# A change to a kernel

A Trainium2 kernel in raw Bass. Each change is traced through the code before it is run; then its result is given, and at the end why.

## The inputs

The reference program's inputs, by name, type and shape:

~~~text
L0_attn_x: float32 [4, 512, 256]
L0_attn_W_K: float32 [16, 128, 256]
L0_attn_W_Q: float32 [16, 128, 256]
L0_attn_W_V: float32 [16, 128, 256]
L0_attn_W_O: float32 [256, 2048]
L0_ffn_down_w: float32 [256, 128]
L0_ffn_down_b: float32 [128]
L0_ffn_up_w: float32 [128, 256]
L0_ffn_up_b: float32 [256]
L0_ffn_router_w: float32 [256, 8]
L0_ffn_router_b: float32 [8]
L0_ffn_shared_w1: float32 [128, 128]
L0_ffn_shared_b1: float32 [128]
L0_ffn_shared_w2: float32 [128, 128]
L0_ffn_shared_b2: float32 [128]
L0_ffn_core_w: float32 [256, 256]
L0_ffn_core_b: float32 [256]
L0_ffn_e0_w1: float32 [128, 128]
L0_ffn_e0_b1: float32 [128]
L0_ffn_e0_w2: float32 [128, 128]
L0_ffn_e0_b2: float32 [128]
L0_ffn_e1_w1: float32 [128, 256]
L0_ffn_e1_b1: float32 [256]
L0_ffn_e1_w2: float32 [256, 128]
L0_ffn_e1_b2: float32 [128]
L0_ffn_e2_w1: float32 [128, 384]
L0_ffn_e2_b1: float32 [384]
L0_ffn_e2_w2: float32 [384, 128]
L0_ffn_e2_b2: float32 [128]
L0_ffn_e3_w1: float32 [128, 512]
L0_ffn_e3_b1: float32 [512]
L0_ffn_e3_w2: float32 [512, 128]
L0_ffn_e3_b2: float32 [128]
L0_ffn_e4_w1: float32 [128, 128]
L0_ffn_e4_b1: float32 [128]
L0_ffn_e4_w2: float32 [128, 128]
L0_ffn_e4_b2: float32 [128]
L0_ffn_e5_w1: float32 [128, 256]
L0_ffn_e5_b1: float32 [256]
L0_ffn_e5_w2: float32 [256, 128]
L0_ffn_e5_b2: float32 [128]
L0_ffn_e6_w1: float32 [128, 384]
L0_ffn_e6_b1: float32 [384]
L0_ffn_e6_w2: float32 [384, 128]
L0_ffn_e6_b2: float32 [128]
L0_ffn_e7_w1: float32 [128, 512]
L0_ffn_e7_b1: float32 [512]
L0_ffn_e7_w2: float32 [512, 128]
L0_ffn_e7_b2: float32 [128]
L0_c: float32 [4, 256]
L0_wmod: float32 [256, 1536]
~~~

## The kernel

This version passes the check below. Parts that the changes do not touch are left out, as marked.

~~~python
from contextlib import ExitStack
import concourse.bass as bass
from concourse import mybir
F32 = mybir.dt.float32
F32R = mybir.dt.float32r
U32 = mybir.dt.uint32
ALU = mybir.AluOpType
ACT = mybir.ActivationFunctionType
AX = mybir.AxisListType
B, S, D, H, DH = 4, 512, 256, 16, 128
NU = B * H
NG = 4
HID = [128, 256, 384, 512, 128, 256, 384, 512]
NC = sum(HID) // 128
ORDER = [3, 2, 0, 1, 4, 5, 6, 7]
PLACE = [n for n, e in enumerate(ORDER) for _ in range(HID[e] // 128)]
LAG = 4
FIRST_ACC = 6
ONE_PIECE = range(13, 55)
EULER = 2.718281828459045
WARM = 60, 16, 12
INV = 1.0 / float(DH) ** 0.5
BIG = 3.0e38
F_W1, F_DOWN, F_CORE, F_SH1, F_SH2, F_UP, F_RT = 0, 2560, 2816, 3328, 3456, 3584, 3840
F_END = 3856
W2_END = NC * 128
C_ID, C_MASK, C_EXM, C_IOTA, C_COST, C_RB, C_ONE, C_END = 0, 128, 640, 800, 808, 816, 824, 832
B_DOWN, B_SH1, B_B1, B_SH2, B_END = 0, 1, 2, 22, 23
P_OFF = [0, 128, 384, 768]
S_AT = [(1, 0), (2, 256), (1, 128), (0, 0)]
S_ORDER = [(1, [0, 2]), (0, [3]), (2, [1])]
T_BLK = [(0, 4), (4, 3), (8, 2), (7, 1)]
def unit(u):
    return u // 16, (u % 16) // 4, u % 4
def attention_plan():
    pre, post = {}, {}
    fill = {}
    def put(where, i, *events):
        where.setdefault(i, []).extend(events)
    put(post, 0, ("ms",))
    for b in (1, 2, 3):
        i = (0, 2, 5)[b - 1]
        if b == 1:
            put(pre, i, ("h", b, 0))
            put(post, i, ("h", b, 1))
            continue
        fill[i] = [[("st", b, 0)], [("st", b, 1)], [("st", b, 2)], [("st", b, 3)]]
        fill[i + 1] = [[("nm", b, 0)], [("nm", b, 1)]]
        put(post, i + 1, ("h", b, 0))
        put(post, i + 2, ("h", b, 1))
    for n in range(4, 16):
        put(pre, 16 * (n // 4 - 1) + 5 + 2 * (n % 4), ("wh", n))
    for n in range(16, 20):
        put(pre, 34 + n, ("wh", n))
    for b in range(2):
        fill[54 + 4 * b] = [[("st", B + b, k)] for k in range(4)]
        fill[55 + 4 * b] = [[("nm", B + b, 0)], [("nm", B + b, 1)]]
        put(post, 55 + 4 * b, ("h2", b, 0))
        put(post, 56 + 4 * b, ("h2", b, 1))
    put(post, 60, ("wh", 20))
    plan = [("mod0",)] + [("st", 0, k) for k in range(4)] + [
        ("silu",), ("nb", 0), ("nm", 0, 0), ("nm", 0, 1), ("mod",), ("wh", 0), ("ld", 2),
        ("h", 0, 0), ("h", 0, 1), ("wh", 1), ("ld", 3),
        ("q", 0), ("st", 1, 0), ("st", 1, 1), ("k", 0), ("wh", 2), ("ld", 4), ("S", 0), ("st", 1, 2), ("st", 1, 3),
        ("q", 1), ("ri", 0), ("k", 1), ("norm", 0), ("nb", 1), ("ty", 0), ("nm", 1, 0), ("nm", 1, 1), ("v", 0, 0),
        ("mg",), ("tr", 0), ("S", 1), ("q", 2), ("ri", 1), ("k", 2), ("norm", 1), ("ty", 1), ("pt", 0), ("mh",), ("v", 0, 1),
        ("wh", 3), ("tr", 1)]
    loads = {0: [5]}
    for i, events in pre.items():
        for ev in events:
            if ev[0] == "wh":
                loads.setdefault(i + 1, []).append(ev[1] + 2)
    for i in range(NU - 3):
        steps = list(fill.get(i, []))
        def add(*events):
            for ev in events:
                plan.append(ev)
                if steps and ev[0] in ("S", "q", "wo", "z", "v"):
                    plan.extend(steps.pop(0))
        add(("S", i + 2), ("q", i + 3), ("ri", i + 2), ("k", i + 3), ("norm", i + 2))
        if i >= 2:
            add(("wo", i // 2 - 1, i % 2))
        add(("ty", i + 2), ("v", i // 2 + 1, i % 2), ("pt", i + 1))
        add(*pre.get(i, []))
        add(("z", i), ("tr", i + 2))
        plan += [("ld", n) for n in loads.get(i, [])]
        plan += [ev for group in steps for ev in group]
        plan += post.get(i, [])
    u = NU - 1
    plan += [("S", u), ("wo", u // 2 - 2, 1), ("v", u // 2, 1), ("ex", u), ("ri", u), ("r", 0), ("rs", 0, 1),
             ("rs", 0, 2), ("pt", u - 1), ("ra",), ("wx", u // 2 - 2, 1), ("b1",)] + [("rs", 0, k) for k in range(3, 10)] + [
             ("dn", 0), ("z", u - 2)]
    return plan + [("norm", u), ("ty", u), ("tr", u), ("z", u - 1), ("ld", 22)]
def ffn_plan():
    last = NU // 2 - 1
    at = {}
    def put(t, j, *events):
        at.setdefault((t, j), []).extend(events)
    def router(b, steps, weights):
        first, exps, rest = steps
        put(*first, ("r", b))
        put(first[0], first[1] + 1, ("rs", b, 1), ("rs", b, 2))
        for c in range(4):
            put(exps[0], exps[1] + c, ("rp", b, c))
        for k, j in enumerate(rest[1], 3):
            put(rest[0], j, ("rs", b, k))
        put(*weights, ("wt", b))
    put(0, 0, ("rs", 0, 10), ("rs", 0, 11), ("rs", 0, 12))
    put(0, 1, ("wo", last - 1, 0), ("rs", 0, 13), ("rs", 0, 14))
    put(0, 2, ("wo", last - 1, 1), ("wh", 21))
    put(0, 3, ("pt", NU - 1))
    put(0, 4, ("wx", last - 1, 1), ("wh", 22))
    put(0, 6, ("wt", 0), ("wl", 0), ("wl", 1), ("wl", 2), ("d0", 0))
    put(0, 7, ("z", NU - 1), ("st", 6, 0), ("st", 6, 1), ("d0", 1))
    put(0, 8, ("wo", last, 0), ("st", 6, 2), ("st", 6, 3), ("d0", 2))
    put(0, 9, ("wo", last, 1), ("wl", 3), ("nb", 6))
    put(0, 10, ("nm", 6, 0))
    put(0, 11, ("dn", 1), ("nm", 6, 1))
    put(0, 12, ("h2", 2, 0))
    put(0, 14, ("h2", 2, 1), ("st", 7, 0))
    put(0, 15, ("st", 7, 1), ("st", 7, 2))
    put(0, 16, ("st", 7, 3), ("dta", 0))
    put(0, 17, ("nb", 7), ("dta", 1))
    put(0, 18, ("nm", 7, 0), ("dta", 2))
    put(0, 19, ("nm", 7, 1))
    put(0, 20, ("dt",))
    router(1, ((0, 5), (0, 6), (0, (11, 11, 11, 12, 12, 14, 14, 15, 15, 15, 16, 16))), (0, 19))
    put(1, 1, ("h2", 3, 0))
    put(1, 3, ("D", 1))
    put(1, 4, ("h2", 3, 1))
    put(1, 5, ("D", 0), ("hs", 0, 0))
    put(1, 7, ("gx", 0, 0), ("hs", 0, 1))
    put(1, 9, ("gx", 0, 1))
    router(2, ((1, 6), (1, 8), (1, (14, 14, 14, 15, 15, 16, 16, 17, 17, 17, 18, 18))), (2, 0))
    router(3, ((2, 4), (2, 5), (2, (11, 11, 11, 12, 12, 14, 14, 15, 15, 15, 16, 16))), (2, 19))
    for t in range(1, B):
        first = t == 1
        put(t, 0, ("xb", t - 1))
        if not first:
            put(t, 3, ("D", t))
        put(t, 7 if first else 6, ("o", t - 1))
        put(t, 12 if first else 8, ("up", t - 1, 0))
        put(t, 14 if first else 9, ("up", t - 1, 1))
        put(t, 11 if first else 9, ("hs", t, 0))
        put(t, 15 if first else 11, ("gx", t, 0), ("hs", t, 1))
        put(t, 18 if first else 14, ("gx", t, 1))
# ... lines 147 to 151 left out
    for n in range(chunks + LAG + 1):
        m = n - LAG
        if 0 <= m < chunks and EXP_OF(m) != EXP_OF(m + 1) and EXP_OF(m) != (0, 1) or m == FIRST_ACC:
            t, e = EXP_OF(m) if m != FIRST_ACC else (0, 1)
            plan.append(("acc", t, e))
# ... lines 157 to 162 left out
        if LAG <= n < chunks + LAG:
            plan.append(("w2", m))
        plan += at.get(divmod(n, NC + 1), [])
    plan += [("ug", B - 1, 0), ("ug", B - 1, 1), ("o", B - 1), ("up", B - 1, 0), ("up", B - 1, 1)]
    return plan
def EXP_OF(n):
    t, j = divmod(n, NC + 1)
    return t, (0 if j == 0 else 1 + PLACE[j - 1])
MISC = {"h": True, "q": True, "k": True, "v": True, "z": True, "wo": False, "h2": True, "r": False,
        "dn": True, "up": False, "wt": False, "D": False, "mg": False, "ms": False, "dt": False}
BY_V = (0, 1, 21, 22)
ACT_NM = ((0, 1), (1, 0), (1, 1), (6, 0), (6, 1), (7, 0), (7, 1))
NB_AT = {0: 1, 1: 2, 6: 3, 7: 4}
OWN = [("acc", B - 1, 8)]
def build(nc, x, ct, wmod, wat, wfa, wfb, cst, bcol, b2, ub, cb, out, scr, scw):
    attention = attention_plan()
    plan = attention + ffn_plan()
    use, rd, last_of, bank_no, used_before = {}, {}, {}, {}, {}
    for n, ev in enumerate(plan):
        if ev[0] in MISC:
            use[ev] = len(use)
            free = range(5 if n < len(attention) else 2)
            bank_no[ev] = min(free, key=lambda k: use[last_of[k]] if k in last_of else -1)
            used_before[ev] = last_of.get(bank_no[ev])
            last_of[bank_no[ev]] = ev
            if MISC[ev[0]]:
# ... lines 189 to 196 left out
    with ExitStack() as ctx:
        def sb(name, cols, dt=F32, parts=128):
            return ctx.enter_context(nc.sbuf_tensor(name, [parts, cols], dt))
        def sem(name):
            return ctx.enter_context(nc.semaphore(name))
        hh, hl = sb("hh", 4096, F32R), sb("hl", 4096, F32R)
        W = [sb("W0", 8192, F32R), sb("W1", 8192, F32R)]
        X = sb("X", 4096)
# ... lines 205 to 216 left out
        sm = sb("sm", 4)
        nb = sb("nb", 4)
        ri = sb("ri", 4)
        wg = sb("wg", 128)
        rt = sb("rt", 256)
# ... lines 222 to 228 left out
        with ExitStack() as att:
            def sa(name, cols, dt=F32):
                return att.enter_context(nc.sbuf_tensor(name, [128, cols], dt))
            qk = sa("qk", 2048, F32R)
            PB = sa("PB", 1280)
# ... lines 234 to 247 left out
        PS = [ctx.enter_context(nc.psum_tensor(f"S{n}", [128, 512], F32)) for n in range(3)]
        PT = [ctx.enter_context(nc.psum_tensor(f"T{n}", [128, 512], F32)) for n in range(2)]
        M = [ctx.enter_context(nc.psum_tensor(f"M{n}", [128, 512], F32)) for n in range(3)]
        HID_AT = PS + M[2:]
        ident = cc[:, C_ID:C_ID + 128]
        Yt = gab[:, 1024:2304]
        mask = cc[:, C_MASK:C_MASK + 512]
        s_x = [sem(f"s_x{b}") for b in range(B)]
        s_xh, s_nb = sem("s_xh"), sem("s_nb")
# ... lines 257 to 260 left out
        mf, mh, me = sem("mf"), sem("mh"), sem("me")
        s_S, s_M, s_E, s_ty = (sem(n) for n in ("s_S", "s_M", "s_E", "s_ty"))
        s_pt = [sem("s_pt0"), sem("s_pt1")]
        s_ph, s_pl, s_pv = sem("s_ph"), sem("s_pl"), sem("s_pv")
# ... lines 265 to 280 left out
        def bank(ev):
            return (M + PT)[bank_no[ev]]
        def hi_done(eng, n):
            eng.wait_ge(s_w1, 1) if n == 1 else eng.wait_ge(s_wh, n + (n == 0))
        def lo_done(eng, n):
            if n in BY_V:
                eng.wait_ge(s_wd, 1 + BY_V.index(n))
            else:
                eng.wait_ge(s_wl, n - 1)
        def hT(b, k):
            s = slice(b * 1024 + k * 512, b * 1024 + k * 512 + 512)
            return hh[:, s], hl[:, s]
        def hTc(b, k, c):
            s = slice(b * 1024 + k * 512 + c * 128, b * 1024 + k * 512 + c * 128 + 128)
            return hh[:, s], hl[:, s]
        def wt(slot, at, n):
            return W[slot][:, at:at + n], W[slot][:, 4096 + at:4096 + at + n]
        def v_at(p, c2):
            s = slice(512 * c2, 512 + 256 * c2)
            return vh[p % 2][:, s], vl[p % 2][:, s]
        def z_half(u, c2):
            e = u % 2
            return 2 * e + c2 if u // 2 % 2 == 0 else e + 2 * c2
        def zs(u):
            if u == NU - 2:
                both = ur[:, 1024:2048].rearrange("p (s a n) -> p s a n", s=2, a=2)
                return both[:, :, 0], both[:, :, 1]
            n, m = z_half(u, 0), z_half(u, 1)
            both = zt[:].rearrange("p (s a n) -> p s a n", s=4, a=2)[:, n:m + 1:m - n]
            return both[:, :, 0], both[:, :, 1]
        def zc(u, c2, c):
            if u == NU - 2:
                o = 1024 + c2 * 512 + 128 * c
                return ur[:, o:o + 128], ur[:, o + 256:o + 384]
            o = z_half(u, c2) * 512 + 128 * c
            return zt[:, o:o + 128], zt[:, o + 256:o + 384]
        def P_blocks(i, j0, n):
            a = P_OFF[i] + 128 * j0
            return PB[:, a:a + 128 * n].rearrange("p (j s c) -> p j c s", s=32, c=4)
        def Y_blocks(k, n):
            return Yt.rearrange("p (c k r) -> p k c r", c=4, k=10)[:, k:k + 3 * n - 2:3]
        def pt_part(t, c):
            return t[:].rearrange("p (b n) -> p b n", b=4)[:, :, 0:224] if c == 0 else \
                t[:].rearrange("p (b n) -> p b n", b=4)[:, :, 256:320]
        def pt_block(t, j):
            k, n = T_BLK[j]
            return t[:].rearrange("p (b k r) -> p k b r", b=4, k=10)[:, k:k + n]
        def u_at(t):
            o = (t % 2) * 1024
            return ur[:, o:o + 512], ur[:, o + 512:o + 1024]
        def gx_at(t, k):
            o = (t % 2) * 1024 + k * 512
            return gxh[:, o:o + 512], gxl[:, o:o + 512]
        def acc_at(t):
            return stage[:, 1024 + (t % 2) * 512:1536 + (t % 2) * 512]
        first_block = {"q": rt[:, 0:128], "k": rt[:, 128:256]}
        def Gs(n):
            k = (n + 2) % 5
            if k == 4:
                return G4h[:], G4l[:]
            return Gr[:, k * 1024:k * 1024 + 512], Gr[:, k * 1024 + 512:k * 1024 + 1024]
        def wb_at(i):
            o = (i % 4 > 1) * 512
            return (gab if i % 4 in (0, 3) else tmp)[:, o:o + 512]
        def wT(t):
            return rows_r[0:96, (t % 2) * 512:512 + (t % 2) * 512]
        def wF(t):
            return fb[0:8, 0:512]
        def xn_at(ev):
            return stage[:, 0:1024] if ev[:2] in (("h2", 2), ("h2", 3)) else tmp[:]
        def lane(pair, a, n):
            return pair[0][:, a:a + n], pair[1][:, a:a + n]
        def piece(n):
            if n < 16:
                return wat[n // 4][:, (n % 4) * 1024:(n % 4) * 1024 + 1024], (n // 4) % 2, (n % 4) * 1024, 1024
            if n < 20:
                a = (n - 16) * 1024
                w = min(1024, F_END - a)
                return wfa[:, a:a + w], 0, a, w
            a = (n - 20) * 1024
            w = min(1024, W2_END - a)
            return wfb[:, a:a + w], 1, a, w
        def piece_after(n):
            if n < 8:
                return None
            if n < 20:
                return ("wo", 8 * (n // 4) - 9, 1)
            return (("q", NU - 1), ("k", NU - 1), ("v", NU // 2 - 1, 1))[n - 20]
        tmp_read = [use[("h", b, 1)] + 1 for b in range(B)] + [use[("h2", b, 1)] + 1 for b in range(B)]
        block = ctx.enter_context(nc.Block())
        @block.sync
        def _(sp):
            def load(n):
                src, _, _, w = piece(n)
                sp.dma_start(stage[:, (n % 2) * 1024:(n % 2) * 1024 + w], src).then_inc(s_st[n % 2], 16)
            def load_x(b):
                sp.dma_start(X[:, b * 1024:b * 1024 + 1024], x[:, b * 1024:b * 1024 + 1024]).then_inc(s_x[b], 16)
# ... lines 378 to 386 left out
            for ev in plan:
# ... lines 388 to 399 left out
                elif ev[0] == "wl":
                    i = ev[1]
                    sp.wait_ge(s_ws[i // 8], 16)
                    if i in (0, 3):
                        sp.wait_ge(me, use[("wo", NU // 2 - 5 + 4 * (i == 3), 1)] + 1)
                    elif i < 3:
                        sp.wait_ge(mf, use[("h2", 1, 1)] + 1)
                    else:
                        sp.wait_ge(s_ac, acc_no[divmod(i - 4, 8)[0], (i - 4) % 8 + 1] + 1)
                    row = i // 8 * 8 + ORDER[i % 8]
                    sp.dma_start(wb_at(i), scw[row:row + 1, :].broadcast_to([128, 512])).then_inc(s_wb[i % 4], 16)
                elif ev[0] == "tr":
                    u = ev[1]
                    sp.wait_ge(s_ty, u + 1)
                    if u >= 2:
                        sp.wait_ge(mf, use[("z", u - 2)] + 1)
                    for b in range(4):
                        src = Yt[32 * b:32 * b + 32, :].rearrange("p (c n) -> p c n", c=4)
                        sp.dma_start(ptl[u % 2][:, 320 * b:320 * b + 320].bitcast(F32), src).then_inc(s_pt[u % 2], 16)
                elif ev == ("z", NU - 1):
                    sp.wait_ge(s_gd, 32)
                    sp.wait_ge(s_pt[1], 64 * (NU // 2))
                    flat = scr[1].rearrange("(o b) n -> o (b n)", o=1)
                    sp.dma_start(gab[:, 1024:2048], flat.broadcast_to([128, 1024])).then_inc(s_gb, 16)
                elif ev[0] == "up" and (ev[2] == 1 or ev[1] == B - 1):
                    _, t, c = ev
                    sp.wait_ge(s_fin, 2 * t + c + 1)
# ... lines 427 to 430 left out
        def _(pool):
# ... lines 432 to 440 left out
            for ev in plan:
# ... lines 442 to 465 left out
                if ev[0] == "acc" and ev[2] > 0 and ev not in OWN:
# ... lines 467 to 470 left out
                    pool.tensor_tensor(acc_at(t), acc_at(t), prod[:, (i % 2) * 512:(i % 2) * 512 + 512],
                                       ALU.add).then_inc(s_pa, 1)
                if ev[0] == "rp" or ev[0] == "rs" and ev[2] == 9:
                    pool.wait_ge(s_rt, 15 * ev[1] + (3 if ev[0] == "rp" else 10))
                    if ev[0] == "rp":
# ... lines 476 to 478 left out
                    pool.tensor_tensor(dst, ebase[:, 0:w], src, ALU.pow).then_inc(s_le, 1)
                if ev == ("wh", 1):
                    _, slot, a, w = piece(1)
                    pool.wait_ge(s_st[1], 16)
                    pool.tensor_copy(wt(slot, a, w)[0], stage[:, 1024:2048]).then_inc(s_w1, 1)
                if ev[0] == "wh" and ev[1] not in BY_V:
                    n = ev[1]
                    _, slot, a, w = piece(n)
                    hi, lo = wt(slot, a, w)
                    hi_done(pool, n)
                    pool.tensor_tensor(lo, stage[:, (n % 2) * 1024:(n % 2) * 1024 + w], hi.bitcast(F32),
                                       ALU.subtract).then_inc(s_wl, 1)
                if ev[0] == "wx" or ev[0] == "wo" and ("wx",) + ev[1:] not in plan:
                    _, p, c2 = ev
                    a = unit(2 * p)[1] * 1024 + c2 * 512
                    pool.wait_ge(me, use[("wo", p, c2)] + 1)
                    if p:
                        pool.wait_ge(s_y, 2 * p + c2 - 1)
                    pool.tensor_tensor(X[:, a:a + 512], X[:, a:a + 512], fb[:, c2 * 512:c2 * 512 + 512],
                                       ALU.add).then_inc(s_y, 1)
                if ev[0] in ("q", "k") and ev[1] in ONE_PIECE:
                    o = (ev[0] == "k") * 1024
                    pool.wait_ge(me, use[ev] + 1)
                    pool.tensor_tensor(first_block[ev[0]], qk[:, o:o + 128].bitcast(F32), qk[:, o + 512:o + 640].bitcast(F32),
                                       ALU.add).then_inc(s_q0, 1)
                if ev[0] == "pt":
                    u = ev[1]
                    hi, lo = pth[u % 2], ptl[u % 2]
                    for c in range(0 if u == NU - 2 else 2):
                        pool.wait_ge(s_ph, 2 * u + c + 1)
                        pool.tensor_tensor(pt_part(lo, c), pt_part(lo, c).bitcast(F32), pt_part(hi, c).bitcast(F32),
                                           ALU.subtract).then_inc(s_pl, 1)
                if ev[0] == "hs":
                    _, t, k = ev
                    pool.wait_ge(me, use[("h2", t, 1)] + 1)
                    pool.wait_ge(mf, use[("h2", 3, 1)] + 1)
                    a, l = hT(t, k)
                    pool.wait_ge(s_xg, 2 * t + k)
                    pool.tensor_tensor(stage[:, 0:512], a.bitcast(F32), l.bitcast(F32), ALU.add).then_inc(s_hs, 1)
                if ev[0] == "xb":
                    t = ev[1]
                    g = gab[:, 1024 + t * 256:1280 + t * 256]
                    if t:
                        pool.wait_ge(s_xb, 2 * t)
                    pool.wait_ge(s_xn, 2 * (B + t) + 2)
                    pool.wait_ge(s_gb, 16)
                    pool.tensor_tensor(gob[:], oub[:], g, ALU.mult).then_inc(s_xb, 1)
                    pool.wait_ge(s_xb, 2 * t + 1)
                    y = X[:, t * 1024:t * 1024 + 1024].rearrange("p (a n) -> p a n", a=4)
                    gg = gob[:].rearrange("p (a n) -> p a n", a=1)
                    pool.tensor_tensor(y, y, gg.broadcast_to([128, 4, 256]), ALU.add).then_inc(s_xb, 1)
                if ev[0] == "up" and ev[1] < B - 1:
                    _, t, c = ev
                    y = X[:, t * 1024 + c * 512:t * 1024 + c * 512 + 512]
                    pool.wait_ge(s_xb, 2 * t + 2)
                    pool.wait_ge(me, use[ev] + 1)
                    pool.tensor_tensor(y, y, fb[:, c * 512:c * 512 + 512], ALU.add).then_inc(s_fin, 1)
        @block.scalar
        def _(act):
            act.dma_start(sil[:, 0:8], ct).then_inc(s_ct, 16)
            def exps(u, ns):
                for n in ns:
                    bk, chunks = S_ORDER[n]
                    act.wait_ge(s_M, 3 * u + n + 1)
                    if u > 0 and n == 0:
                        act.wait_ge(s_ty, u)
                    for i in chunks:
                        w = 128 * (i + 1)
                        a = S_AT[i][1]
                        ins = act.activation(PB[:, P_OFF[i]:P_OFF[i] + w], PS[bk][:, a:a + w], ACT.Exp,
                                             bias=nb[:, i:i + 1], scale=-1.0, accum_out=sm[:, i:i + 1])
                    ins.then_inc(s_E, 1)
            for ev in plan:
                kind = ev[0]
                if kind == "mod0":
                    act.wait_ge(s_ct, 16)
                    act.activation(sil[:, 8:16], sil[:, 0:8], ACT.Exp, scale=-1.0).then_inc(s_sil, 1)
                elif kind == "b1":
                    act.wait_ge(s_bc, 16)
                    act.activation(g0[:, 0:20], bc[:, B_B1:B_B1 + 20], ACT.Gelu).then_inc(s_g0, 1)
                elif kind == "wh" and ev[1] != 1:
                    n = ev[1]
                    _, slot, a, w = piece(n)
                    act.wait_ge(s_st[n % 2], 16 * (n // 2 + 1))
                    if piece_after(n):
                        act.wait_ge(mf, use[piece_after(n)] + 1)
                    act.copy(wt(slot, a, w)[0], stage[:, (n % 2) * 1024:(n % 2) * 1024 + w]).then_inc(s_wh, 1)
                elif kind == "nm" and ev[1:] in ACT_NM:
                    _, n, k = ev
                    b = n % B
                    dst = stage if n >= 6 else tmp
                    act.wait_ge(s_nb, NB_AT[n])
                    if n == 6:
                        act.wait_ge(s_wd, 1 + BY_V.index(22))
                    elif n and k == 0:
                        act.wait_ge(mf, tmp_read[n - 1])
                    for c in (2 * k, 2 * k + 1):
                        s = slice(b * 1024 + 256 * c, b * 1024 + 256 * c + 256)
                        ins = act.activation(dst[:, 256 * c:256 * c + 256], X[:, s], ACT.Identity,
                                             bias=rs[:, 8 + c:9 + c], scale=rs[:, 4 + c:5 + c])
                    ins.then_inc(s_xn, 1)
                elif kind in ("h", "h2"):
                    _, b, k = ev
                    o = 0 if kind == "h" else 16
                    act.wait_ge(mf, use[ev] + 1)
                    if use[ev] == 0:
                        act.wait_ge(s_mc, 1)
                    bias = modt[:, o + 4 * k + b:o + 4 * k + b + 1]
                    scale = modt[:, o + 8 + 4 * k + b:o + 9 + 4 * k + b]
                    act.activation(hT(b, k)[0], bank(ev)[:], ACT.Identity, bias=bias, scale=scale).then_inc(mh, 1)
                    act.activation(bank(ev)[:], bank(ev)[:], ACT.Identity, bias=bias, scale=scale).then_inc(s_v, 1)
                elif kind == "norm":
                    u = ev[1]
                    act.wait_ge(s_ri, u + 1)
                    for i in (1, 0, 2, 3):
                        p = PB[:, P_OFF[i]:P_OFF[i] + 128 * (i + 1)]
                        act.activation(p, p, ACT.Copy, scale=ri[:, i:i + 1]).then_inc(s_P3, 1)
                elif kind in ("q", "k", "v", "z"):
                    act.wait_ge(mf, use[ev] + 1)
                    if kind == "q":
                        dst = qk[:, 0:512]
                    elif kind == "k":
                        dst = qk[:, 1024:1536]
                    elif kind == "v":
                        dst = v_at(ev[1], ev[2])[0]
                    else:
                        dst = zs(ev[1])[0]
                    src = bank(ev)[:].rearrange("p (s n) -> p s n", s=2) if kind == "z" else bank(ev)[:]
                    if kind == "v" and ev[2] == 1:
                        act.copy(v3[ev[1] % 2][:], bank(ev)[:, 256:512])
                        src = bank(ev)[:, 0:256]
                    act.copy(dst, src).then_inc(mh, 1)
                    if kind == "q" and ev[1] >= 2:
                        exps(ev[1] - 1, [1, 2])
                elif kind == "ex" or kind == "S" and ev[1] < NU - 1:
                    u = ev[1]
                    exps(u, [0] if 1 <= u < NU - 1 else [0, 1, 2])
                elif kind == "ra":
                    act.wait_ge(s_rt, 3)
                    act.activation(rt[:, 64:96], rt[:, 32:64], ACT.Exp).then_inc(s_ra, 1)
                elif kind == "pt":
                    u = ev[1]
                    act.wait_ge(s_pt[u % 2], 64 * (u // 2 + 1))
                    for c in range(2):
                        act.copy(pt_part(pth[u % 2], c), pt_part(ptl[u % 2], c).bitcast(F32)).then_inc(s_ph, 1)
                elif kind == "dn":
                    t = ev[1]
                    act.wait_ge(mf, use[ev] + 1)
                    if t:
                        act.wait_ge(me, use[("dn", t - 1)] + 1)
                    act.activation(u_at(t)[0], bank(ev)[:], ACT.Gelu,
                                   bias=bc[:, B_DOWN:B_DOWN + 1]).then_inc(mh, 1)
                    act.activation(bank(ev)[:], bank(ev)[:], ACT.Gelu,
                                   bias=bc[:, B_DOWN:B_DOWN + 1]).then_inc(s_v, 1)
                elif kind == "gx":
                    _, t, k = ev
                    act.wait_ge(s_xl, 2 * t + k)
                    if t >= 2:
                        act.wait_ge(mf, use[("up", t - 2, 1)] + 1)
                    act.wait_ge(s_hs, 2 * t + k + 1)
                    act.activation(stage[:, 512:1024], stage[:, 0:512], ACT.Gelu).then_inc(s_v, 1)
                    act.activation(gx_at(t, k)[0], stage[:, 0:512], ACT.Gelu).then_inc(s_xg, 1)
                elif kind == "w1":
                    n = ev[1]
                    t, j = divmod(n, NC + 1)
                    bias = bc[:, B_SH1:B_SH1 + 1] if j == 0 else bc[:, B_B1 + j - 1:B_B1 + j]
                    if n == 3:
                        act.wait_ge(s_ty, NU)
                    act.wait_ge(s_f1, n + 1)
                    act.activation(Gs(n)[0], HID_AT[n % 4][:], ACT.Gelu, bias=bias).then_inc(s_gh, 1)
                    act.activation(HID_AT[n % 4][:], HID_AT[n % 4][:], ACT.Gelu, bias=bias).then_inc(s_v, 1)
        @block.tensor
        def _(pe):
            def mm3(o, lhs, rhs, start, stop, **kw):
                pe.matmul(o, lhs[0], rhs[0], start=start, stop=False, **kw)
                pe.matmul(o, lhs[0], rhs[1], start=False, stop=False, **kw)
                return pe.matmul(o, lhs[1], rhs[0], start=False, stop=stop, **kw)
            pe.wait_ge(s_z, 1)
            def warm(n):
                for _ in range(n):
                    pe.matmul(PT[0][:, 0:128], Dz[:], Dz[:], start=True, stop=True)
            warm(WARM[0])
            ln_no = 0
            for ev in plan:
                kind = ev[0]
                if kind in MISC:
                    m = use[ev]
                    o = bank(ev)
                    if used_before[ev] and kind != "dt":
                        pe.wait_ge(me, use[used_before[ev]] + 1)
                if kind == "mod":
                    pe.wait_ge(s_wm, 16)
                    pe.wait_ge(s_sil, 2)
                    wm = PB[:, 0:1024].rearrange("p (k n) -> p k n", k=2)
                    sl = sil[:, 16:24].rearrange("p (k n) -> p k n", k=2)
                    for n in range(4):
                        for k in range(2):
                            ins = pe.matmul(PS[0][:, 4 * n:4 * n + 4], wm[:, k, 128 * n:128 * n + 128], sl[:, k, :],
                                            start=(k == 0), stop=(k == 1))
                    ins.then_inc(s_mod, 1)
# ... lines 679 to 685 left out
                elif kind == "ms":
# ... lines 687 to 690 left out
                    ins.then_inc(mf, 1)
                elif kind in ("h", "h2"):
                    _, b, k = ev
                    if k == 0:
# ... lines 695 to 725 left out
                elif kind == "S":
# ... lines 727 to 733 left out
                    kk = (qk[:, 1024:1536], qk[:, 1536:2048])
                    for n, (bk, chunks) in enumerate(S_ORDER):
                        if u > 0:
                            pe.wait_ge(s_E, 3 * u - 3 + n + 1)
                        for i in chunks:
                            a, w = S_AT[i][1], 128 * (i + 1)
                            if i == 0 and u in ONE_PIECE:
                                pe.matmul(PS[bk][:, a:a + w], first_block["q"], first_block["k"], start=True, stop=True)
                            else:
                                ins = mm3(PS[bk][:, a:a + w], lane(q, 128 * i, 128), lane(kk, 0, w), True, True)
                        ins.then_inc(s_S, 1)
                elif kind == "z":
# ... lines 746 to 749 left out
                    for c in range(2):
                        if u == NU - 2:
                            pe.wait_ge(s_pv, c + 1)
                        else:
                            pe.wait_ge(s_pl, 2 * u + 1 + c - 2 * (u > NU - 2))
                        if c == 1:
                            pe.matmul(o[:, 384:512], v3[e][:, va:va + 128], pt_block(ptl[u % 2], 3).bitcast(F32),
# ... lines 757 to 773 left out
                elif kind == "r":
                    b = ev[1]
                    lo_done(pe, 19)
                    pe.wait_ge(me, use[("h2", b, 1)] + 1)
                    both = W[0][:].rearrange("p (a n) -> p a n", a=2)
                    for c in range(4):
# ... lines 780 to 785 left out
                elif kind == "dn":
                    t = ev[1]
                    lo_done(pe, 19)
                    pe.wait_ge(me, use[("h2", t, 1)] + 1)
                    for k in range(2):
                        ins = mm3(o[:], wt(0, F_DOWN + 128 * k, 128), hT(t, k), k == 0, k == 1)
                    ins.then_inc(mf, 1)
                elif kind == "w1":
# ... lines 794 to 801 left out
                    else:
                        pe.wait_ge(s_E, 3 * NU)
                    a = F_SH1 if j == 0 else F_W1 + 128 * (j - 1)
                    mm3(HID_AT[n % 4][:], wt(0, a, 128), u_at(t), True, True).then_inc(s_f1, 1)
                elif kind == "w2":
                    n = ev[1]
                    t, j = divmod(n, NC + 1)
                    X_ = acc_no[EXP_OF(n)]
# ... lines 810 to 819 left out
                elif kind == "dta":
                    o = bank(("dt",))
                    if ev[1] == 0:
                        lo_done(pe, 22)
                        pe.wait_ge(s_gz, 1)
                        pe.wait_ge(me, use[used_before[("dt",)]] + 1)
                    for c in range(7 * ev[1], min(NC, 7 * ev[1] + 7)):
                        both = W[1][:].rearrange("p (a n) -> p a n", a=2)[:, :, 128 * c:128 * c + 128]
                        ins = pe.matmul(o[0:16, 0:256].rearrange("p (a n) -> p a n", a=2), g0z[:, 16 * c:16 * c + 16], both,
# ... lines 829 to 856 left out
                elif kind == "up":
                    _, t, c2 = ev
                    pe.wait_ge(s_xl, 2 * t + 2)
                    for c in range(2):
# ... lines 861 to 864 left out
                        pe.wait_ge(s_oc, t + 1 + (c2 if t == B - 1 else 0))
                        ins = mm3(oo, lane((oh, ol), 128 * cx, 128), wt(0, F_UP, 256), False, c == 1 or t < B - 1)
                    ins.then_inc(mf, 1)
        @block.vector
        def _(v):
            chain = [0]
            s_l = ctx.enter_context(nc.semaphore("s_l"))
            def link(ins):
                chain[0] += 1
                ins.then_inc(s_l, 1)
                v.wait_ge(s_l, chain[0])
            def bcast(ap, shape):
                return ap.broadcast_to(shape)
            def per(ap):
                return bcast(ap.rearrange("p (a n) -> p a n", n=1), [128, 4, 8])
# ... lines 880 to 939 left out
            def silu():
                v.wait_ge(s_ct, 16)
                v.wait_ge(s_sil, 1)
                link(v.tensor_scalar(sil[:, 16:24], sil[:, 8:16], 1.0, None, ALU.add))
                link(v.reciprocal(sil[:, 16:24], sil[:, 16:24]))
                v.tensor_tensor(sil[:, 16:24], sil[:, 16:24], sil[:, 0:8], ALU.mult).then_inc(s_sil, 1)
            xv = 0
            for ev in plan:
# ... lines 948 to 950 left out
                elif kind == "mod":
                    v.wait_ge(s_mod, 1)
                    v.tensor_copy(modt[:, 0:8], PS[0][:, 0:8])
                    v.tensor_scalar(modt[:, 8:16], PS[0][:, 8:16], 1.0, None, ALU.add).then_inc(s_mc, 1)
                elif kind == "mg":
                    v.wait_ge(s_b, 48)
# ... lines 957 to 961 left out
                elif kind == "ms":
                    v.wait_ge(mf, use[ev] + 1)
                    v.tensor_copy(modt[:, 16:24], bank(ev)[:, 0:8])
                    v.tensor_scalar(modt[:, 24:32], bank(ev)[:, 8:16], 1.0, None, ALU.add).then_inc(me, 1)
                elif kind == "wh" and ev[1] in BY_V:
                    n = ev[1]
                    _, slot, a, w = piece(n)
# ... lines 969 to 974 left out
                elif kind == "st":
# ... lines 976 to 985 left out
                        v.wait_ge(s_xh, 16)
                    if k < 2:
                        for c in (2 * k, 2 * k + 1):
                            ins = v.bn_stats(mv[:, 8 + 6 * c:14 + 6 * c], X[:, b * 1024 + 256 * c:b * 1024 + 256 * c + 256])
                        ins.then_inc(s_st_, 1)
                    elif k == 2:
                        v.wait_ge(s_st_, 3 * n + 2)
                        for c in range(4):
                            ins = v.bn_aggr(mv[:, 2 * c:2 * c + 2], mv[:, 8 + 6 * c:14 + 6 * c])
                        ins.then_inc(s_st_, 1)
                    else:
                        v.wait_ge(s_st_, 3 * n + 3)
                        v.tensor_scalar(rs[:, 0:4], mv[:, 1:8:2], 1e-5, None, ALU.add).then_inc(s_ve, 1)
                elif kind == "nb":
                    n = ev[1]
                    v.wait_ge(s_r0, n + 1)
                    v.scalar_tensor_tensor(out=rs[:, 8:12], in0=mv[:, 0:8:2], scalar=-1.0, in1=rs[:, 4:8],
                                           op0=ALU.mult, op1=ALU.mult).then_inc(s_nb, 1)
                elif kind == "nm" and ev[1:] not in ACT_NM:
                    _, n, k = ev
                    b = n % B
                    dst = tmp[:]
                    if n:
                        v.wait_ge(mf, tmp_read[n - 1])
                    v.wait_ge(s_r0, n + 1)
                    for c in (2 * k, 2 * k + 1):
                        ins = v.tensor_scalar(dst[:, 256 * c:256 * c + 256],
                                              X[:, b * 1024 + 256 * c:b * 1024 + 256 * c + 256],
                                              mv[:, 2 * c:2 * c + 1], rs[:, 4 + c:5 + c], ALU.subtract, ALU.mult)
                    ins.then_inc(s_xn, 1)
                elif kind in ("h", "h2"):
                    _, b, k = ev
                    hi, lo = hT(b, k)
                    xv += 1
                    v.wait_ge(mh, rd[ev] + 1)
                    v.wait_ge(s_v, xv)
                    v.tensor_tensor(lo, bank(ev)[:], hi.bitcast(F32), ALU.subtract).then_inc(me, 1)
                elif kind in ("q", "k", "v", "z"):
                    v.wait_ge(mh, rd[ev] + 1)
                    if kind == "q":
                        hi, lo = qk[:, 0:512], qk[:, 512:1024]
                    elif kind == "k":
                        hi, lo = qk[:, 1024:1536], qk[:, 1536:2048]
                    elif kind == "v":
                        hi, lo = v_at(ev[1], ev[2])
                    else:
                        hi, lo = zs(ev[1])
                    src = bank(ev)[:].rearrange("p (s n) -> p s n", s=2) if kind == "z" else bank(ev)[:]
                    if kind == "v" and ev[2] == 1:
                        src = bank(ev)[:, 0:256]
                    v.tensor_tensor(lo, src, hi.bitcast(F32), ALU.subtract).then_inc(me, 1)
                elif kind == "S":
                    u = ev[1]
                    if u > 0:
                        v.wait_ge(s_E, 3 * u)
                    else:
                        v.wait_ge(s_c, 16)
                    for n, (bk, chunks) in enumerate(S_ORDER):
                        v.wait_ge(s_S, 3 * u + n + 1)
                        for i in chunks:
                            a, w = S_AT[i][1], 128 * (i + 1)
                            ins = v.tensor_tensor_reduce(PS[bk][:, a:a + w], PS[bk][:, a:a + w],
                                                         mask[:, 512 - w:512], -INV, BIG, ALU.add, ALU.min,
                                                         nb[:, i:i + 1])
                        ins.then_inc(s_M, 1)
                elif kind == "ri":
                    u = ev[1]
                    v.wait_ge(s_E, 3 * u + 3)
                    if u:
                        v.wait_ge(s_P3, 4 * u)
                    v.reciprocal(ri[:], sm[:]).then_inc(s_ri, 1)
                elif kind == "ty":
                    u = ev[1]
                    if u:
                        v.wait_ge(s_pt[(u - 1) % 2], 64 * ((u - 1) // 2 + 1))
                    for n, i in enumerate((1, 0, 2)):
                        v.wait_ge(s_P3, 4 * u + n + 1)
                        v.transpose(Y_blocks(i, i + 1), P_blocks(i, 0, i + 1))
                    v.wait_ge(s_P3, 4 * u + 4)
                    v.transpose(Y_blocks(3, 3), P_blocks(3, 0, 3))
                    v.transpose(Y_blocks(7, 1), P_blocks(3, 3, 1)).then_inc(s_ty, 1)
                elif ev == ("pt", NU - 2):
                    for c in range(2):
                        v.wait_ge(s_ph, 2 * NU - 3 + c)
                        v.tensor_tensor(pt_part(ptl[0], c), pt_part(ptl[0], c).bitcast(F32),
                                        pt_part(pth[0], c).bitcast(F32), ALU.subtract).then_inc(s_pv, 1)
                elif kind == "wo":
                    _, p, c2 = ev
                    b = unit(2 * p)[1]
                    v.wait_ge(mf, use[ev] + 1)
                    if p:
                        v.wait_ge(s_y, 2 * p + c2 - 1)
                    if p == 0:
                        v.wait_ge(s_g, 16)
                    if p == NU // 2 - 1:
                        v.wait_ge(s_ws[0], 16)
                    ga = gab[:, b * 256:b * 256 + 256].rearrange("p (a n) -> p a n", a=1)
                    v.tensor_tensor(fb[:, c2 * 512:c2 * 512 + 512].rearrange("p (a n) -> p a n", a=2),
                                    bank(ev)[:].rearrange("p (a n) -> p a n", a=2), bcast(ga, [128, 2, 256]),
                                    ALU.mult).then_inc(me, 1)
                elif kind in ("r", "rs"):
                    b, k = ev[1], (0 if kind == "r" else ev[2])
                    if (b, k) == (0, 10):
                        v.tensor_scalar(wgw[:, 0:384], cc[:, 0:384], 0.0, None, ALU.mult)
                        v.tensor_scalar(Dm[:], cc[0:96, 0:128], 0.0, None, ALU.mult)
                        link(v.tensor_copy(wgw[:, 384:512], ident))
                    if k:
                        v.wait_ge(s_rt, 15 * b + k)
                    router(ev, b, k).then_inc(s_rt, 1)
                elif kind == "d0":
                    k = ev[1]
                    gz = g0[:, 20:180].rearrange("p (a n) -> p a n", n=8)
                    z3 = g0z[:].rearrange("p (a n) -> p a n", n=16)
                    if k == 0:
                        v.wait_ge(s_g0, 1)
                        a = g0[:, 0:20].rearrange("p (a n) -> p a n", n=1)
                        ex = cc[:, C_EXM:C_EXM + 160].rearrange("p (a n) -> p a n", n=8)
                        v.tensor_tensor(gz, ex, bcast(a, [128, 20, 8]), ALU.mult).then_inc(s_d0, 1)
                    elif k == 1:
                        v.wait_ge(s_d0, 1)
                        v.tensor_copy(z3[:, :, 0:8], gz).then_inc(s_d0, 1)
                    else:
                        v.wait_ge(s_d0, 2)
                        v.tensor_tensor(z3[:, :, 8:16], gz, z3[:, :, 0:8].bitcast(F32), ALU.subtract).then_inc(s_gz, 1)
                elif kind == "dta" and ev[1] == 2:
                    o = bank(("dt",))
# ... lines 1112 to 1121 left out
                elif kind == "wt":
                    v.wait_ge(mf, use[ev] + 1)
                    if ev[1] == 0:
                        v.wait_ge(s_y, 2 * (NU // 2 - 2) + 1)
                    else:
                        v.wait_ge(s_ws[ev[1] - 1], 16)
# ... lines 1128 to 1226 left out
def kernel(**inputs):
# ... lines 1228 to 1230 left out
    A = {k: np.asarray(v) for k, v in inputs.items()}
    f = "L0_ffn_"
    def rowsplit(w):
        k = w.shape[0] // 128
        return w.reshape(k, 128, -1).transpose(1, 0, 2).reshape(128, -1)
    def perhead(w):
        return w.reshape(4, 4, 128, 2, 128).transpose(0, 4, 3, 1, 2).reshape(4, 128, 1024)
# ... lines 1238 to 1255 left out
    cst[32:48, C_ONE:C_ONE + 8] = np.tile(np.eye(8), (2, 1))
# ... lines 1257 to 1259 left out
    ins = {
        "x": rowsplit(A["L0_attn_x"].reshape(2048, 256)),
        "ct": rowsplit(np.ascontiguousarray(A["L0_c"].T)),
        "wmod": np.concatenate([rowsplit(wm[:, 0:512]), rowsplit(wm[:, 512:])], 1),
        "wat": wat, "wfa": wfa, "wfb": wfb, "cst": cst, "bcol": bcol, "b2": b2,
        "ub": A[f + "up_b"][None], "cb": A[f + "core_b"][None],
# ... lines 1266 to 1268 left out
    for name, a in ins.items():
        arrays["in_" + name] = np.ascontiguousarray(a)
        aps[name] = nc.dram_tensor("in_" + name, a.shape, F32, kind="ExternalInput").ap()
    out = nc.dram_tensor("out_0", (128, 4096), F32, kind="ExternalOutput").ap()
    scr = nc.dram_tensor("scr", (2, 4, 256), F32, kind="Internal").ap()
    scw = nc.dram_tensor("scw", (8 * B, 512), F32, kind="Internal").ap()
# ... lines 1275 to 1279 left out
~~~

## The check

Each version is built for the chip and then run in the instruction-level simulator with its race detector on. The run must end, and the outputs must be finite and agree with the reference within bounds. A version can fail by a data race, a semaphore race, a deadlock, NaN or inf, wrong values, a read of memory that it has not written, or a refusal by the build. The simulator fills memory that was never written with NaN and refuses most reads of bytes that still belong to an earlier tile. The race detector takes semaphore waits and drains, with what follows from them, as order. Queue order serves between TensorE's matmuls and transposes, except in the row-tile case below; on another engine it does not order a compute instruction's write after an earlier compute instruction's read, whatever the distance. It also counts as data races, when nothing orders them, two engines on one PSUM bank and 32-partition quadrant, reads included; two matmuls from different row tiles of one tiling mode into one bank and quadrant; and two Pool instructions in which different Q7 cores both read or both write the same 16 partitions, the cores being counted from each operand's start partition. A wait on an engine's compute instruction covers its earlier compute instructions. Most reads of SBUF or PSUM bytes last written under another tensor's name are refused, padding included.

## Change 1, to the kernel above

~~~diff
--- before.py
+++ after.py
@@ -29,11 +29,12 @@
 P_OFF = [0, 128, 384, 768]
 S_AT = [(1, 0), (2, 256), (1, 128), (0, 0)]
 S_ORDER = [(1, [0, 2]), (0, [3]), (2, [1])]
+MAX_NO = [1, 4, 2, 3]
 T_BLK = [(0, 4), (4, 3), (8, 2), (7, 1)]
 def unit(u):
     return u // 16, (u % 16) // 4, u % 4
 def attention_plan():
-    pre, post = {}, {}
+    pre, mid, post = {}, {}, {}
     fill = {}
     def put(where, i, *events):
         where.setdefault(i, []).extend(events)
@@ -46,8 +47,8 @@
             continue
         fill[i] = [[("st", b, 0)], [("st", b, 1)], [("st", b, 2)], [("st", b, 3)]]
         fill[i + 1] = [[("nm", b, 0)], [("nm", b, 1)]]
-        put(post, i + 1, ("h", b, 0))
-        put(post, i + 2, ("h", b, 1))
+        put(mid, (i + 2, 0), ("h", b, 0))
+        put(mid, (i + 2, 1), ("h", b, 1))
     for n in range(4, 16):
         put(pre, 16 * (n // 4 - 1) + 5 + 2 * (n % 4), ("wh", n))
     for n in range(16, 20):
@@ -55,8 +56,8 @@
     for b in range(2):
         fill[54 + 4 * b] = [[("st", B + b, k)] for k in range(4)]
         fill[55 + 4 * b] = [[("nm", B + b, 0)], [("nm", B + b, 1)]]
-        put(post, 55 + 4 * b, ("h2", b, 0))
-        put(post, 56 + 4 * b, ("h2", b, 1))
+        put(mid, (56 + 4 * b, 0), ("h2", b, 0))
+        put(mid, (56 + 4 * b, 1), ("h2", b, 1))
     put(post, 60, ("wh", 20))
     plan = [("mod0",)] + [("st", 0, k) for k in range(4)] + [
         ("silu",), ("nb", 0), ("nm", 0, 0), ("nm", 0, 1), ("mod",), ("wh", 0), ("ld", 2),
@@ -77,12 +78,16 @@
                 plan.append(ev)
                 if steps and ev[0] in ("S", "q", "wo", "z", "v"):
                     plan.extend(steps.pop(0))
-        add(("S", i + 2), ("q", i + 3), ("ri", i + 2), ("k", i + 3), ("norm", i + 2))
+        add(("S", i + 2))
+        add(*mid.get((i, 0), []))
+        add(("q", i + 3), ("k", i + 3), ("ri", i + 2), ("norm", i + 2))
         if i >= 2:
             add(("wo", i // 2 - 1, i % 2))
-        add(("ty", i + 2), ("v", i // 2 + 1, i % 2), ("pt", i + 1))
-        add(*pre.get(i, []))
-        add(("z", i), ("tr", i + 2))
+        add(("ty", i + 2))
+        add(*mid.get((i, 1), []))
+        add(("v", i // 2 + 1, i % 2), ("pt", i + 1))
+        add(*(ev for ev in pre.get(i, []) if ev[0] != "wh"))
+        add(("z", i), *(ev for ev in pre.get(i, []) if ev[0] == "wh"), ("tr", i + 2))
         plan += [("ld", n) for n in loads.get(i, [])]
         plan += [ev for group in steps for ev in group]
         plan += post.get(i, [])
@@ -539,10 +544,10 @@
             def exps(u, ns):
                 for n in ns:
                     bk, chunks = S_ORDER[n]
-                    act.wait_ge(s_M, 3 * u + n + 1)
                     if u > 0 and n == 0:
                         act.wait_ge(s_ty, u)
                     for i in chunks:
+                        act.wait_ge(s_M, 4 * u + MAX_NO[i])
                         w = 128 * (i + 1)
                         a = S_AT[i][1]
                         ins = act.activation(PB[:, P_OFF[i]:P_OFF[i] + w], PS[bk][:, a:a + w], ACT.Exp,
@@ -609,10 +614,12 @@
                         src = bank(ev)[:, 0:256]
                     act.copy(dst, src).then_inc(mh, 1)
                     if kind == "q" and ev[1] >= 2:
-                        exps(ev[1] - 1, [1, 2])
-                elif kind == "ex" or kind == "S" and ev[1] < NU - 1:
+                        exps(ev[1] - 1, [1, 2] if ev[1] == 2 else [0, 1])
+                    if kind == "k" and ev[1] >= 3:
+                        exps(ev[1] - 1, [2])
+                elif kind == "ex" or kind == "S" and ev[1] < 2:
                     u = ev[1]
-                    exps(u, [0] if 1 <= u < NU - 1 else [0, 1, 2])
+                    exps(u, [0] if u == 1 else [0, 1, 2])
                 elif kind == "ra":
                     act.wait_ge(s_rt, 3)
                     act.activation(rt[:, 64:96], rt[:, 32:64], ACT.Exp).then_inc(s_ra, 1)
@@ -1044,10 +1051,9 @@
                         v.wait_ge(s_S, 3 * u + n + 1)
                         for i in chunks:
                             a, w = S_AT[i][1], 128 * (i + 1)
-                            ins = v.tensor_tensor_reduce(PS[bk][:, a:a + w], PS[bk][:, a:a + w],
-                                                         mask[:, 512 - w:512], -INV, BIG, ALU.add, ALU.min,
-                                                         nb[:, i:i + 1])
-                        ins.then_inc(s_M, 1)
+                            v.tensor_tensor_reduce(PS[bk][:, a:a + w], PS[bk][:, a:a + w],
+                                                   mask[:, 512 - w:512], -INV, BIG, ALU.add, ALU.min,
+                                                   nb[:, i:i + 1]).then_inc(s_M, 1)
                 elif kind == "ri":
                     u = ev[1]
                     v.wait_ge(s_E, 3 * u + 3)
~~~

### Trace

1. The diff, hunk by hunk.
- `MAX_NO = [1, 4, 2, 3]`: new table, chunk i to an `s_M` count.
- `mid` dict: new plan slots.
- `("h", b, 0/1)` for b = 2, 3 move into trip i+2 (4 and 7); this touches `hh`/`hl`, `tmp` and the MISC banks.
- `("h2", 0/1, ·)` move into trips 56 and 60.
- Main loop: `ri` now follows `k`; `mid` events come after `S` and after `ty`; `wh` comes after `z`.
- `exps`: the group wait `s_M >= 3u+n+1` becomes a per-chunk wait `4u + MAX_NO[i]`; this touches `PS[0..2]`, `nb`, `PB`, `sm`.
- ACT dispatch: for u = 2 to 62, groups 0 and 1 run after `q(u+1)` and group 2 after `k(u+1)`.
- VectorE `S`: every `tensor_tensor_reduce` increments `s_M`, four per unit.

2. Counts on `s_M`. `S_ORDER = [(1,[0,2]), (0,[3]), (2,[1])]`, so VectorE issues chunks 0, 2, 3, 1, which gives counts 4u+1, 4u+2, 4u+3, 4u+4. The table says chunk 0→1, chunk 2→2, chunk 3→3, chunk 1→4, and these match. For u = 0 the waits are 1, 2, 3, 4; for u = 63 they are 253 to 256. VectorE is the only incrementer in the printed lines, so each value has a single source and `nb[:, i]` is written before its exp reads it.

3. Coverage of `exps` on `s_E`.
- u = 0: the `S` event runs [0,1,2].
- u = 1: `S` runs [0], and `q 2` runs [1,2]; `k 2` adds nothing because of `ev[1] >= 3`.
- u = 2 to 62: `q(u+1)` runs [0,1] and `k(u+1)` runs [2]; the last is trip 60 with `q 63`, `k 63`.
- u = 63: `ex` runs [0,1,2], since u ≠ 1.
Each unit gives three increments in the order n = 0, 1, 2, so the waits `3u-3+n+1` on PE and `3u`, `3u+3` on VectorE keep their meaning.

4. Banks of the score chunks. `S_AT` places chunk 0 in `PS[1][:, 0:128]`, chunk 2 in `PS[1][:, 128:512]`, chunk 3 in `PS[0][:, 0:512]` and chunk 1 in `PS[2][:, 256:512]`. `PS[1]` is `[128, 512]` fp32, 2 KiB per partition, which is one bank. Chunks 0 and 2 therefore share a bank on all four quadrants.

5. Is ACT's exp of chunk 0 ordered against VectorE's reduce of chunk 2? Before the change, `ins.then_inc(s_M, 1)` sat on the last reduce of the group (chunk 2), and ACT waited for it before touching `PS[1]`. Now u = 0 runs as follows.
- VectorE waits `s_S >= 1`, reduces `PS[1][:, 0:128]` and raises `s_M` to 1. It then issues the reduce that reads and writes `PS[1][:, 128:512]` with no wait between.
- ACT, at `("S", 0)`, runs `act.wait_ge(s_M, 4*0 + MAX_NO[0])`, that is ≥ 1, and then `activation(PB[:, 0:128], PS[1][:, 0:128], Exp, ...)`.
The wait covers only the chunk 0 reduce and what precedes it.

6. Does another wait close the gap? For u = 0 the `s_ty` wait is skipped by `u > 0`. ACT's earlier waits (`mf` for `q 0` and `k 0`, `s_st` for `wh 2`) concern work that lies before the `S 0` reduces. VectorE's chunk 2 reduce waits on nothing from ACT's exp: `s_E >= 3u` belongs to the previous unit, and u = 0 waits on `s_c` instead. Neither access is ordered before the other.

For u = 2 to 62 the exps come after `act.wait_ge(mf, use[("q", u+1)] + 1)`. The head of the PE `q` code is left out. A wait there on `me` from an event after `S u` on VectorE could cover some units, in trips with a `mid` event for instance. For u = 0 and u = 1 the exp runs at the `S` event itself, before ACT waits on the next `q`, so no such cover exists. For u = 1 the extra wait `s_ty >= 1` covers `ty 0`, which precedes `S 1` on VectorE.

The Trainium skill, "PSUM — Partial Sum Buffer", states that ScalarE and VectorE on one bank and quadrant collide even when their columns are disjoint, and that guarding must go by bank × quadrant rather than by address. The check counts that pairing as a data race. The conflict on `PS[1]` is present at unit 0 on every schedule, because no semaphore relates the two instructions.

7. The other chunks. The exp of chunk 2 waits 4u+2, after both `PS[1]` reduces. Chunk 3 (4u+3) and chunk 1 (4u+4) are alone in their banks. PE's next write to each bank waits for `s_E` of that group. These three are ordered.

8. Deadlock from the `k`/`ri` swap, trip 0.
- VectorE order: S2, q3, k3, ri2, ty2.
- ACT order: q3 copy, exps(2,[0,1]), k3 copy, exps(2,[2]), norm2.
- VectorE's q3 and k3 need `mh` from ACT's copies. The k3 copy sits behind exps that need `s_M` ≤ 11 from S2, already issued, and `s_ty >= 2` from `ty 1` in the prologue.
- `ri 2` waits `s_E >= 9`, raised by exps(2,[2]) after the k3 copy, and `norm 2` follows it.
No cycle forms in this chain.

9. Moved `h` events. `h(2,0)` and `h(2,1)` land in trip 4, and `h(3,·)` in trip 7. `unit(u)` gives batch 2 at u = 8, and `q 8` is in trip 5; batch 3 starts at u = 12, and `q 12` is in trip 9. `v(4,0)` is in trip 6. The producers still precede their readers in plan order. `nm(2,·)` in trip 3 precedes them, and `nm(3,0)` in trip 6 waits on `tmp_read[2]` from trip 4. `h2(1,1)` sits in trip 60, before `("r", 0)`. The PE body of `h` is left out.

10. Moved `wh`. `loads` still derives from `pre`, so `ld n+2` comes in the following trip. `wh 4` stays in trip 5, now after `z 5`. `piece_after(8)` is `("wo", 7, 1)`, which is trip 17, and `wh 8` is in trip 21. `wh 20` after trip 60 waits on `q 63` of the same trip. Bank numbers are recomputed from the plan, so `used_before` follows the new order. The SP load waits are left out.

11. Weighing. The counts in steps 2 and 3 agree, steps 7 to 10 show no cycle in the printed lines, no allocation grows, and no new operand type appears, so the build should accept the kernel. The fault in steps 5 and 6 is certain and comes in the prologue at `("S", 0)`, ahead of anything the reordered loop could cause. The forecast is a data race on bank `PS[1]` between ACT's exp of chunk 0 and VectorE's reduce of chunk 2.

Verdict before the run: it fails with a data race (chance of passing: 4 in 100).

### Result

The version failed with a data race.

~~~text
PsumBankConflict: PSUM bank conflict (core 0): Activation READ(S1) and the earlier DVE WRITE(S1) both use PSUM bank 1, partitions 0-31, and nothing orders them: the earlier instruction is DVE instruction #31 and engine Activation is only synchronized with DVE instructions through #30.
Prior Instruction I-9619 : DVE TENSOR_TENSOR_REDUCE_ADD_MIN out=[dt.float32@S1_set+128:[[512, 128], [1, 384]], dt.float32@nb_set+2:[[4, 128], [1, 1]]] in=[dt.float32@S1_set+128:[[512, 128], [1, 384]], dt.float32@cc_set+256:[[832, 128], [1, 384]], 300000000000000000000000000000000000000, -0.08838834764831843] isa_opcode=174 verify=True op_name=TENSOR_TENSOR_REDUCE_ADD_MIN rd1_en=True subdim=0 shape=CustomDveShape.TTSS imm2=0.0 row=1 perf_max=0 stateful=False 
Current Instruction I-1518 : ACT Activation wait:S[s_M]>=1 out=[dt.float32@PB_set:[[1280, 128], [1, 128]], dt.float32@sm_set:[[4, 128], [1, 1]]] in=[dt.float32@S1_set:[[512, 128], [1, 128]], dt.float32@nb_set:[[4, 128], [1, 1]], -1, 0] func=ActivationFunctionType.Exp 
~~~

## Trying a fix

Step 5 found it: the ACT exp reads `S1` columns 0-127 after `s_M` >= 1, synchronised with DVE only through #30, chunk 0's reduce. DVE #31 is chunk 2's reduce on columns 128-511 of that bank. Entry 0 of `MAX_NO` must count both.

~~~diff
--- before.py
+++ after.py
@@ -30,5 +30,5 @@
 S_AT = [(1, 0), (2, 256), (1, 128), (0, 0)]
 S_ORDER = [(1, [0, 2]), (0, [3]), (2, [1])]
-MAX_NO = [1, 4, 2, 3]
+MAX_NO = [2, 4, 2, 3]
 T_BLK = [(0, 4), (4, 3), (8, 2), (7, 1)]
 def unit(u):
~~~

Chunk 0's exp now waits for `s_M` >= 4u+2, which covers both reduces on `PS[1]`. Chunks 3 and 1 keep their own counts and banks. VectorE raises 4u+2 without waiting on this unit's exps, so no cycle is added. The risk is a second fault in the reordered plan, in the moved `h`, `h2` or `wh` events whose PE and SP waits are partly left out; the printed waits look consistent. Chance of passing: 86 in 100.

The patched version passed the check.

The run confirms that `s_M` >= 4u+2 before chunk 0's exp clears the race and that the reordered plan passes with it; it was not run on a chip. This cures the fault and keeps the moves of `h`, `h2` and `wh`. It gives up the overlap of chunk 0's exp with chunk 2's reduce: the four counts now order ScalarE as the former group waits did, so the finer `s_M` gains no overlap. No hunk was tested alone.

## Why change 1 failed

The deciding rule is that two engines may not use one PSUM bank and 32-partition quadrant unordered, even on disjoint columns; the Trainium skill, "PSUM — Partial Sum Buffer", states it. Before the change, one increment after each bank group's last reduce protected these lines.

A chip would be harmed too where the two overlap in time: that page reports a collision error and mostly wrong reads (not run for this kernel).

The trace in hindsight. The forecast was right. Steps 4 to 6 decided it and hold: chunks 0 and 2 share `PS[1]`, and the wait for chunk 0 left the chunk 2 reduce uncovered.

The possible cover for u = 2 to 62 in step 6, the `h` body in step 9 and the load waits in step 10 rested on left-out lines. The patched version keeps the plan reordering and passes, which settles steps 8 to 10 for the simulator. Whether anything covered units from u = 2 on was not tested, since the repair changes the count for every unit.

To carry over. When a semaphore between two engines that use PSUM is refined from one increment per group to one per chunk, map each chunk to its PSUM bank and check that every producer instruction on that bank and quadrant is ordered before or after the consumer's access, not only the one that wrote its columns.
